# A change to a kernel

A Trainium2 kernel in raw Bass. Each change is traced through the code before it is run; then its result is given, and at the end why.

## The inputs

From the reference program:

~~~python
kernel_name = 'mk_conv_preact_d2_conv_nchw64_25e247'
~~~

The reference program's inputs, by name, type and shape:

~~~text
x: float32 [16, 64, 112, 112]
L0_conv_conv_w: float32 [4, 64, 64, 3, 3]
L0_conv_att_w1: float32 [16, 64]
L0_conv_att_w2: float32 [4, 16]
L1_conv_w1: float32 [2, 4, 16, 16]
L1_conv_w2: float32 [2, 4, 16, 16]
L1_conv_b1: float32 [2, 4, 16]
L1_conv_b2: float32 [2, 4, 16]
~~~

## The kernel

This version passes the check below. Parts that the changes do not touch are left out, as marked.

~~~python
import concourse.bass as bass
from concourse import mybir
from contextlib import ExitStack
import numpy as np
B, C, H, W = 16, 64, 112, 112
NEXP = 4
HID = 16
HW = H * W
PC = 32
UNITS = C // PC
TURN = 4
HALF = H // 2
GROUP_N = 2 * HW
WP = W + 2
ROWS = 8
NCONV = H // ROWS
TAPS = 9 * C
NS1 = PC // 2
JG = 2
NG = W // (4 * JG)
NB = 3
ZW = NB * H
RW = NB * HALF
EG = 4
NE = PC // EG
CH = 8
NCH = HALF // CH
CK = CH * W
RG = 4
NR = PC // 2 // RG
RB = NB * 64
TLC = 8
NTL = PC // TLC
LW = 128
SPILL = LW - W
S5 = 5.0
EPS = 1e-5
def _constants():
# ... lines 39 to 45 left out
    def matrix(f):
        n, p = H, (len(f) - 1) // 2
        m = np.zeros((n, n))
        for o in range(n):
            for t, v in enumerate(f):
                k = o + t - p
                k = -1 - k if k < 0 else (2 * n - 1 - k if k >= n else k)
                m[k, o] += v
        return m
    H0, H1, G0, G1 = (matrix(f) for f in (h0, h1, g0, g1))
    P = H0 @ G0
    def split(m):
        hi = m.astype(np.float16)
        return hi, (m - hi.astype(np.float64)).astype(np.float16)
# ... lines 60 to 91 left out
    c["m1s"] = np.concatenate([np.repeat(np.tile(m1[hp].reshape(2, 4), (PC, 1)), PC, 1) for hp in (0, 1)], 1)
    c["m1s"] = np.tile(c["m1s"], (2, 1)).astype(np.float32)
# ... lines 94 to 106 left out
    c["gsel"] = np.tile(gs, (1, UNITS))
    c["half"] = np.full((128, 1), -0.5, np.float32)
    return c, dict(mix=float(h0.sum() * h1.sum()), hh=float(h1.sum() ** 2), low=float((h0.sum() * g0.sum()) ** 2))
CONSTS, SUMS = _constants()
def dynconv_dtcwt_kernel(nc, A, out):
    fp32, fp16 = mybir.dt.float32, mybir.dt.float16
    ALU, ACT, AX = mybir.AluOpType, mybir.ActivationFunctionType, mybir.AxisListType
    ctx = ExitStack()
    with ctx:
        def sb(name, shape, dt):
            return ctx.enter_context(nc.sbuf_tensor(name, shape, dt))
# ... lines 118 to 124 left out
        m2w = sb("m2w", [128, UNITS, 2, 128], fp16)
# ... lines 126 to 134 left out
        T = sb("T", [H, 2, 2, W // 2, PC, 2], fp16)
# ... lines 136 to 138 left out
        TL = TLw[:, :, 0:PC * W].rearrange("p a (c w) -> p a c w", w=W)
        Y2w = sb("Y2", [128, 4 * PC * W + SPILL], fp16)
        Y2 = Y2w[:, 0:4 * PC * W].rearrange("p (a b c w) -> p a b c w", a=2, b=2, c=PC)
        x0 = Y2w[:].bitcast(fp32)[:, 0:HALF * W]
        Y1w = sb("Y1", [128, 2 * PC * W + SPILL], fp16)
        Y1 = Y1w[:, 0:2 * PC * W].rearrange("p (a c w) -> p a c w", a=2, c=PC)
        squares = Y1w[0:W, :].bitcast(fp32)
        sq = squares[:, 0:2 * ROWS * C].rearrange("p (s n) -> p s n", s=2)
        acc = squares[:, 2 * ROWS * C:3 * ROWS * C]
        ZN, RN = 2 * JG * ZW, 2 * JG * NB * HALF
        zr = sb("zr", [128, ZN + RN], fp32)
        Z = zr[:, 0:ZN].bitcast(fp16).rearrange("p (s d j n) -> p s d j n", s=2, d=2, j=JG)
        rt = zr[:, ZN:ZN + RN].rearrange("p (j b i) -> p j b i", j=2 * JG, b=NB)
        cw = zr[:, 0:(NEXP - 1) * TAPS]
        R = sb("R", [128, 2, 2, 2 * JG, RB], fp16)
        lt = sb("lt", [H, RG, H], fp32)
        RP = sb("RP", [H, 2, PC // 2, H], fp16)
        Iw = sb("I", [W, 2, 4 * EG * H + SPILL], fp16)
        bias_parts = Iw[0:64, 0, 0:4 * EG * H].rearrange("p (g h) -> p g h", h=H)
        I = Iw[:, :, 0:4 * EG * H].rearrange("p s (a c l h) -> p s a c l h", a=2, c=EG, l=2)
        O = sb("O", [H, 2, EG, W], fp32)
        wc = sb("wc", [128, TAPS], fp32)
# ... lines 161 to 178 left out
        LOG, MX, NMX, SUM, RSUM, EXPD, AW = (sm[:, 10:14], sm[:, 14:15], sm[:, 15:16], sm[:, 16:17], sm[:, 17:18],
                                             sm[:, 20:24], sm[:, 24:28])
        TM = sm[:, 9:10]
        PS = ctx.enter_context(nc.psum_tensor("PS", [128, 8, 512], fp32))
        names = """weights_in stats_in consts_in bst_done pads setup_chain bias_image bias_hi bias_rest bias_lo bias_rows chunk_norm chunk_hi chunk_lo
            a_chain groups pow0 att1 logits expd
            conv_done x1_lo sq_done acc_done x1_last x1_sum sums_done group_sums m0_diag g_chain pow1 scale_row
            shift_sums s1_done t_hi t_lo s2_done z_hi z_lo m1_done r_full r_hi r_lo m2_full m2_done y2_hi y_hi y_lo
            rp_full rp_hi rp_lo tl_done i1_done i_hi i_lo f_done o_ready""".split()
        S = {n: ctx.enter_context(nc.semaphore(n)) for n in names}
        xc_in = [ctx.enter_context(nc.semaphore(f"xc_in{s}")) for s in range(2)]
        xs_in = [ctx.enter_context(nc.semaphore(f"xs_in{s}")) for s in range(2)]
        cw_in = ctx.enter_context(nc.semaphore("cw_in"))
        x0_in = [ctx.enter_context(nc.semaphore(f"x0_in{q}")) for q in range(NCH)]
        o_out = [ctx.enter_context(nc.semaphore(f"o_out{s}")) for s in range(2)]
        block = ctx.enter_context(nc.Block())
        def bands(slot, part):
            return R[:, slot, part, :, :].rearrange("p j (b n) -> p j b n", b=NB)[:, :, :, 0:HALF]
        xin = A["x"].rearrange("b c (f n) -> b f c n", f=2)
        outv = out.rearrange("b c h w -> b h c w")
        A_MOMENTS, A_VARIANCE, A_POOLED, A_HIDDEN, A_LOGITS, A_LINKS = 2, 6, 8, 9, 12, 22
        G_SUMS, G_POW, G_SCALES, G_BIAS, G_ROWS, G_LINKS, N_SETUP = 1, 5, 9, 11, 13, 15, 6
        S1_BANKS, I_BANKS, F_BANKS = (2, 3, 4, 6), (0, 2), (4, 5)
        NEXT_BANKS = (7, 6)
        Y_BANKS, Y_FIRST = ((4, 7), (5, 6)), 3
        Z_BANKS, Z_SECOND = 0, 6
        SPLIT = NE // 2
        RP_STEPS, TL_FIRST = (4, 7, 10, 12), 3
        XS_CHUNKS = (NCH - NCH // 2, NCH // 2)
        def y_banks(g):
            return Y_BANKS[g % 2 if g >= Y_FIRST else 0]
        def next_steps(e):
            return range(2 * e + 1 + (e > 3), 2 * e + 3 + (e >= 3))
        def pairs(first, last, body, unroll=2, skip=0):
            for t in range(skip, (last - first) // unroll):
                for o in range(unroll):
                    body(t * unroll + (first + o), o, t)
        def straight(first, last, body, unroll=2):
            for i in range(first, last):
                body(i, (i - first) % unroll, (i - first) // unroll)
        @block.sync
        def _(sp):
            def load_chunk(n, q):
                for f in range(2):
                    c0 = (q % NCH) * CK
                    sp.dma_start(xc[64 * f:64 * f + 64, q % 2, :],
                                 xin[bass.ds(n, 1), f, :, c0:c0 + CK].rearrange("a c n -> (a c) n"))\
                      .then_inc(xc_in[q % 2], 16)
            def first_loads_of(n, nn):
                for q in range(2):
                    sp.wait_ge(S["chunk_lo"], nn * NCH - 1 + q)
                    sp.nop(nofuse=True)
                    load_chunk(n, q)
            def measure_loads(n, nn):
                for q in range(2, NCH + 2):
                    sp.wait_ge(S["bst_done"], nn * 2 * NCH + 2 * (q - 1))
                    sp.nop(nofuse=True)
                    load_chunk(n, q)
            def stack_rows(q):
                for part in range(2):
                    for f in range(2):
                        r0 = 1 + f * HALF + q * CH
                        sp.dma_start(xs[64 * part:64 * part + 64, r0:r0 + CH, :],
                                     xring[64 * f:64 * f + 64, q % 2, part, :, :]).then_inc(xs_in[q % 2], 16)
            def stack_pairs(q):
                for odd in range(2):
                    for f in range(2):
                        m0 = (f * HALF + q * CH) // 2 + 1 - odd
                        sp.dma_start(xp[64 * odd:64 * odd + 64, m0:m0 + CH // 2, :],
                                     xring[64 * f:64 * f + 64, q % 2, 0, 1 - odd:CH:2, :]).then_inc(xs_in[q % 2], 16)
            def load_experts():
                sp.dma_start(cw, A["cw"][:, 0:(NEXP - 1) * TAPS]).then_inc(cw_in, 16)
            def store_and_split(n, u, p, after, later, nn):
                if p == 1:
                    sp.wait_ge(S["m1_done"], (u + 1) * NG)
                    sp.wait_ge(S["r_lo"], (u + 1) * NG)
                    load_experts()
                def store(e):
                    sp.wait_ge(S["o_ready"], u * NE + e + 1)
                    sp.dma_start(outv[bass.ds(n, 1), :, e * EG + p * PC:(e + 1) * EG + p * PC, :].rearrange("a h c w -> (a h) c w"),
                                 O[:, e % 2, :, :]).then_inc(o_out[e % 2], 16)
                store(0)
                for e in range(1, NE):
                    store(e)
                    if p == 1 and e == NE - 2:
                        first_loads_of(later, nn + 1)
                    q = p * SPLIT + (e - 1) // 2
                    if q >= NCH:
                        continue
                    if e % 2:
                        sp.wait_ge(S["chunk_lo"], nn * NCH + q + 1)
                        if q + 2 < NCH:
                            load_chunk(after, NCH + q + 2)
                        stack_rows(q)
                    if e % 2 == 0 or e == NE - 1:
                        stack_pairs(q)
            for s in range(2):
                sp.sem_inc(o_out[s], 16)
            sp.dma_start(xc[:, 0, 0:512], A["m1raw"]).then_inc(S["weights_in"], 16)
            sp.dma_start(rt[:, :, :, :].rearrange("p a b c -> p (a b c)")[:, 0:256], A["m2raw"]).then_inc(S["weights_in"], 16)
            for name in first_loads:
                sp.dma_start(k[name][:], A[name]).then_inc(S["weights_in"], 16)
            for q in range(NCH):
                for f in range(2):
                    sp.dma_start(x0[64 * f:64 * f + 64, q * CK:(q + 1) * CK], xin[0, f, :, q * CK:(q + 1) * CK])\
                      .then_inc(x0_in[q], 16)
            for name in stat_loads:
                sp.dma_start(k[name][:], A[name]).then_inc(S["stats_in"], 16)
            for name in late_loads:
# ... lines 288 to 313 left out
        def _(pe):
            mm = nc.tensor.matmul
            HI_LO = ((0, 0), (0, 1), (1, 0))
            def x1_channel(part, ch):
                return x1w[0:W, bass.ds((part * C + ch) * H, LW)]
            def group_moments(nn):
                pe.wait_ge(S["a_chain"], nn * A_LINKS + A_MOMENTS)
                mm(PS[:, 5, 0:2], k["selg"][:], sm[:, 0:2], start=True, stop=True)
                mm(PS[:, 5, 2:3], k["selc"][:], sm[:, 0:1], start=True, stop=True).then_inc(S["groups"], 1)
            def attention_hidden(nn):
                pe.wait_ge(S["a_chain"], nn * A_LINKS + A_POOLED)
                pe.nop(nofuse=True)
                mm(PS[0:HID, 5, 4:5], k["aw1"][:], POOL[0:C, :], start=True, stop=True).then_inc(S["att1"], 1)
            def attention_logits(nn):
                pe.wait_ge(S["a_chain"], nn * A_LINKS + A_HIDDEN)
                mm(PS[:, 5, 8:8 + NEXP], hb, k["aw2"][:], start=True, stop=True).then_inc(S["logits"], 1)
# ... lines 330 to 358 left out
            def row_step(u, g, used=None, banks=Z_BANKS, lo_wait=None):
# ... lines 360 to 362 left out
                for part in range(2):
                    if part and lo_wait is not None:
                        pe.wait_ge(S["t_lo"], lo_wait)
                    for jp in range(JG):
# ... lines 367 to 376 left out
            def mix1(u, p, g, slot, reuse):
                pe.wait_ge(S["z_hi"], u * NG + g + 1)
                if reuse:
                    pe.wait_ge(S["r_full"], u * NG + g)
                for n, (dpart, wpart, hp) in enumerate((d, w, q) for d, w in HI_LO for q in range(2)):
                    if n == 4:
                        pe.wait_ge(S["z_lo"], u * NG + g + 1)
                    for jj in range(2):
                        r = slice(64 * jj, 64 * jj + 64)
                        mv = Z[r, slot, dpart, :, :].rearrange("p j (b q i) -> p j b q i", b=NB, q=2)[:, :, :, hp, :]
                        i = mm(PS[:, 2 + jj, 0:JG * RW], m1w[r, p, hp, wpart, :], mv, start=(n == 0), stop=(n == 5))
                i.then_inc(S["m1_done"], 1)
            def mix2(u, p, g, slot):
                banks = y_banks(g)
                pe.wait_ge(S["r_hi"], u * NG + g + 1)
                if g != 0 and g != Y_FIRST:
                    used = g - 1 if g < Y_FIRST else g - 2
                    pe.wait_ge(S["y_hi"], u * NG + used + 1)
                    pe.wait_ge(S["y_lo"], u * NG + used + 1)
                def halves(dpart, wpart):
                    for jj in range(2 * JG):
                        o1 = PS[:, banks[1], 0:256].rearrange("p (c w) -> p c w", w=4 * JG)[:, :, 2 * jj:2 * jj + 2]
                        for hp in range(2):
                            i = mm(o1[64 * hp:64 * hp + 64], R[:, slot, dpart, jj, 0:64], m2w[:, p, wpart, 64 * hp:64 * hp + 64],
                                   start=(jj == 0 and dpart + wpart == 0), stop=(jj == 2 * JG - 1 and dpart == 1),
                                   skip_group_check=True)
                    return i
                def full(dpart, wpart):
                    for jj in range(2 * JG):
                        o2 = PS[:, banks[0], :].rearrange("p (q w) -> p q w", w=4 * JG)[:, :, 2 * jj:2 * jj + 2]
                        i = mm(o2, R[:, slot, dpart, jj, 64:192], m2w[:, p, wpart, :],
                               start=(jj == 0 and dpart + wpart == 0), stop=(jj == 2 * JG - 1 and dpart == 1),
                               skip_group_check=True)
                    return i
                full(0, 0)
                full(0, 1)
                pe.wait_ge(S["r_lo"], u * NG + g + 1)
                i = full(1, 0)
                i.then_inc(S["m2_full"], 1)
# ... lines 416 to 419 left out
            def rows_low(u, e):
                if e >= 2:
                    pe.wait_ge(S["i_hi"], u * NE + e - 1)
                    pe.wait_ge(S["i_lo"], u * NE + e - 1)
                if e % (NE // NR) == 0:
                    pe.wait_ge(S["rp_hi"], u * NR + e // (NE // NR) + 1)
                    pe.wait_ge(S["rp_lo"], u * NR + e // (NE // NR) + 1)
                for c in range(EG):
                    a, ch = 224 * (c % 2), e * EG + c
                    for n, (dpart, f) in enumerate(HI_LO):
                        mm(PS[:, I_BANKS[e % 2] + c // 2, a:a + 112], TLw[:, dpart, bass.ds(ch * W, LW)], RP[:, f, ch // 2, :],
                           start=(c % 2 == 0 and n == 0), stop=False, skip_group_check=True)
# ... lines 432 to 444 left out
            def cols_residual(u, p, e):
                if e >= 2:
                    pe.wait_ge(S["o_ready"], u * NE + e - 1)
                bank = F_BANKS[e % 2]
                for c in range(EG):
                    ch = p * PC + e * EG + c
                    mm(PS[:, bank, 112 * c:112 * c + 112], x1w[:, bass.ds(ch * H, LW)], k["irest"][:], start=(c == 0), stop=False,
                       skip_group_check=True)
                    mm(PS[:, bank, 112 * c:112 * c + 112], x1_channel(1, ch), k["irest"][0:W, :], start=False, stop=False,
                       skip_group_check=True)
            def cols_bands(u, e):
                pe.wait_ge(S["i_hi"], u * NE + e + 1)
                pe.wait_ge(S["i_lo"], u * NE + e + 1)
                for c in range(EG):
                    for dpart, band, f in ((0, 0, 0), (0, 0, 112), (1, 0, 0), (0, 1, 224), (1, 1, 224)):
                        n0 = ((dpart * EG + c) * 2 + band) * H
                        i = mm(PS[:, F_BANKS[e % 2], 112 * c:112 * c + 112], Iw[:, e % 2, n0:n0 + LW],
                               k["icol"][:, f:f + 112], start=False,
                               stop=(band == 1 and dpart == 1 and c == EG - 1), skip_group_check=True)
                i.then_inc(S["f_done"], 1)
            def shift_sums(nn):
                pe.wait_ge(S["g_chain"], nn * G_LINKS + G_SCALES)
                for p in range(UNITS):
                    for n, (dpart, wpart, hp) in enumerate((d, w, q) for d, w in HI_LO for q in range(2)):
                        i = mm(PS[:, 5, 2 * C + p:2 * C + p + 1], m1w[0:64, p, hp, wpart, :], shift16[0:64, dpart, p:p + 1],
                               start=(n == 0), stop=(n == 5), skip_group_check=True)
                i.then_inc(S["shift_sums"], 1)
            def mixing(u, p, sums, early, between, small_read):
                if p == 0:
                    sums()
                    pe.wait_ge(S["t_hi"], (u + 1) * NS1)
                    row_step(u, 0, lo_wait=(u + 1) * NS1)
                row_step(u, 1, banks=Z_SECOND)
                mix1(u, p, 0, 0, False)
                row_step(u, 2, 1)
                mix1(u, p, 1, 1, True)
                early()
                for g in range(3, NG):
                    row_step(u, g, g)
                    if g - 3 == Y_FIRST:
                        small_read()
                    mix2(u, p, g - 3, (g - 3) % 2)
                    if g - 3 == 1:
                        between()
                    mix1(u, p, g - 1, (g - 1) % 2, True)
                mix2(u, p, NG - 3, (NG - 3) % 2)
                mix1(u, p, NG - 1, (NG - 1) % 2, True)
                pe.wait_ge(S["tl_done"], (u + 1) * NTL)
                pe.wait_ge(S["z_lo"], (u + 1) * NG)
                rows_low(u, 0)
                mix2(u, p, NG - 2, 0)
                mix2(u, p, NG - 1, 1)
                pe.wait_ge(S["r_full"], (u + 1) * NG)
                rows_low(u, 1)
                pe.wait_ge(S["y_hi"], u * NG + NG - 1)
                pe.wait_ge(S["y_lo"], u * NG + NG - 1)
                pe.wait_ge(S["bias_rows"], 16 * 4 * EG)
                cols_residual(u, p, 0)
                if p == 0:
                    column_step(u + 1, 1, 0, NEXT_BANKS[0], 0)
# ... lines 505 to 535 left out
            def chunk_in(n, q):
                pe.wait_ge(xs_in[q % 2], n * (128 * XS_CHUNKS[q % 2]) + 128 * (q // 2 + 1))
            def first_bank(n):
                pe.wait_ge(S["a_chain"], (n + 1) * A_LINKS)
                chunk_in(n, 0)
                chunk_in(n, 1)
                conv_bank(0, 0)
# ... lines 543 to 557 left out
                def conv(kk, o, t):
                    pe.wait_ge(S["x1_sum"], b * NCONV + kk - 1)
                    conv_bank(kk, o)
# ... lines 561 to 586 left out
                def scale_row():
                    pe.wait_ge(S["g_chain"], b * G_LINKS + G_ROWS)
                    mm(PS[:, 5, C:2 * C], ones32[0:C, :], gd[:, :, :].rearrange("p a g -> p (a g)"), start=True,
                       stop=True).then_inc(S["scale_row"], 1)
                def next_moments():
                    pe.wait_ge(S["g_chain"], (b + 1) * G_LINKS)
                    group_moments(b + 1)
# ... lines 594 to 606 left out
        def _(act):
            copy = nc.scalar.copy
            def conv(b, kk, slot, reuse, last=False):
                act.wait_ge(S["conv_done"], b * NCONV + kk + 1)
                hi = copy(x1[:, 0, :, bass.ds(kk * ROWS, ROWS)], PS[0:W, 6 + slot, :].rearrange("p (r c) -> p c r", r=ROWS))
                if last:
                    hi.then_inc(S["x1_last"], 1)
                    act.wait_ge(S["x1_lo"], (b + 1) * NCONV)
                if reuse:
                    act.wait_ge(S["acc_done"], b * NCONV + kk - 1)
                nc.scalar.activation(sq[:, slot, :], PS[0:W, 6 + slot, :], ACT.Square).then_inc(S["sq_done"], 1)
            def t_hi(u, s, bank):
                act.wait_ge(S["s1_done"], u * NS1 + s + 1)
                copy(T[:, 0, :, :, bass.ds(s * 2, 2), :].rearrange("p l v c q -> p (l v) (c q)"),
                     PS[0:H, bank, 0:448].rearrange("p (n m) -> p n m", m=4)).then_inc(S["t_hi"], 1)
            def z_hi(u, p, g, slot, reuse=True, banks=Z_BANKS):
                act.wait_ge(S["s2_done"], u * NG + g + 1)
                if reuse:
                    act.wait_ge(S["m1_done"], u * NG + g - 1)
                nc.scalar.activation(Z[:, slot, 0, :, :], PS[:, banks:banks + JG, 0:ZW], ACT.Copy,
                                     scale=scol[:, p:p + 1]).then_inc(S["z_hi"], 1)
            def r_full(u, p, g, reuse=True):
                act.wait_ge(S["m1_done"], u * NG + g + 1)
                if reuse:
                    act.wait_ge(S["r_lo"], u * NG + g)
                for i, c0, c1 in ((0, 0, 2 * HALF), (1, 2 * HALF, NB * HALF)):
                    ins = nc.scalar.activation(rt[:, :, :, :].rearrange("p (j q) b i -> p q j (b i)", j=JG)[:, :, :, c0:c1],
                                               PS[:, 2:4, 0:JG * RW].rearrange("p q (j n) -> p q j n", j=JG)[:, :, :, c0:c1],
                                               ACT.Relu, bias=b1s[:, i, p:p + 1])
                ins.then_inc(S["r_full"], 1)
            def y_hi(u, g, banks):
                act.wait_ge(S["m2_full"], u * NG + g + 1)
                w = bass.ds(g * (4 * JG), 4 * JG)
                copy(Y2[:, 0, :, :, w], PS[:, banks[0], :].rearrange("p (q c w) -> p q c w", q=2, w=4 * JG))\
                    .then_inc(S["y2_hi"], 1)
                act.wait_ge(S["m2_done"], u * NG + g + 1)
                copy(Y1[:, 0, :, w], PS[:, banks[1], 0:256].rearrange("p (c w) -> p c w", w=4 * JG))\
                    .then_inc(S["y_hi"], 1)
            def rp_hi(u, r):
                act.wait_ge(S["rp_full"], u * NR + r + 1)
                copy(RP[:, 0, bass.ds(r * RG, RG), :].rearrange("p g h -> p (g h)"), lt[:].rearrange("p g h -> p (g h)"))\
                    .then_inc(S["rp_hi"], 1)
            def i_hi(u, e):
                act.wait_ge(S["i1_done"], u * NE + e + 1)
                if e >= 2:
                    act.wait_ge(S["f_done"], u * NE + e - 1)
                copy(I[:, e % 2, 0, :, :, :].rearrange("p (a c) l h -> p a (c l h)", a=2),
                     PS[0:W, I_BANKS[e % 2]:I_BANKS[e % 2] + 2, 0:448])\
                    .then_inc(S["i_hi"], 1)
            def ring_hi(nn, q, slot, source, stacked):
                act.wait_ge(S["chunk_norm"], nn * NCH + q + 1)
                if stacked is not None:
                    act.wait_ge(xs_in[slot], (nn * XS_CHUNKS[slot] + stacked) * 128)
                copy(xring[:, slot, 0, :, 1:1 + W], source.rearrange("p (r w) -> p r w", r=CH))\
                    .then_inc(S["chunk_hi"], 1)
            def mixing(u, p, biased):
                z_hi(u, p, 0, 0, False)
                z_hi(u, p, 1, 1, False, Z_SECOND)
                if p == 0:
                    biased()
                r_full(u, p, 0, False)
                for g in range(2, NG):
                    z_hi(u, p, g, g % 2)
                    if g >= 3:
                        y_hi(u, g - 3, y_banks(g - 3))
                    r_full(u, p, g - 1)
                    if g - 1 in RP_STEPS:
                        rp_hi(u, RP_STEPS.index(g - 1))
                y_hi(u, NG - 3, y_banks(NG - 3))
                r_full(u, p, NG - 1)
                y_hi(u, NG - 2, y_banks(NG - 2))
                y_hi(u, NG - 1, y_banks(NG - 1))
                if p == 0:
                    t_hi(u + 1, 0, NEXT_BANKS[0])
            def inverse(u, p, nn, small):
                i_hi(u, 0)
                for e in range(NE - 1):
                    if p == 0:
                        for s in next_steps(e)[:2]:
                            t_hi(u + 1, s, NEXT_BANKS[s % 2])
                    i_hi(u, e + 1)
                    if p == 0:
                        for s in next_steps(e)[2:]:
                            t_hi(u + 1, s, NEXT_BANKS[s % 2])
                    q = p * SPLIT + e // 2
                    if e % 2 == 0 and q < NCH:
                        ring_hi(nn, q, q % 2, xc[:, (q + 1) % 2, :], q // 2 if q >= 2 else None)
                    if e == 0:
                        small()
            def expo(nn):
                act.wait_ge(S["a_chain"], nn * A_LINKS + A_LOGITS)
                nc.scalar.activation(EXPD, LOG, ACT.Exp, bias=NMX, accum_out=SUM).then_inc(S["expd"], 1)
            act.wait_ge(S["bias_image"], 1)
            copy(bias_parts, bias).then_inc(S["bias_hi"], 1)
            act.wait_ge(S["bias_rest"], 1)
            copy(bias_parts[32:64], bias[32:64]).then_inc(S["bias_lo"], 1)
            act.wait_ge(S["pads"], 1)
            for q in range(NCH):
                ring_hi(0, q, q % 2, x0[:, q * CK:(q + 1) * CK], q // 2 if q >= 2 else None)
                if q == 1:
                    expo(0)
            act.wait_ge(S["consts_in"], 16 * len(late_loads))
            conv(0, 0, 0, False)
            with act.Fori(0, B) as b:
                conv(b, 1, 1, False)
                pairs(2, NCONV - 2, lambda kk, o, t: conv(b, kk, o, True))
# ... lines 713 to 715 left out
                for s in range(NS1):
                    t_hi(u0, s, S1_BANKS[s % 4])
                act.wait_ge(S["g_chain"], b * G_LINKS + G_SCALES)
                mixing(u0, 0, lambda: act.wait_ge(S["g_chain"], b * G_LINKS + G_BIAS))
                inverse(u0, 0, b + 1, lambda: None)
                mixing(u1, 1, None)
# ... lines 722 to 724 left out
        def _(dve):
            v = nc.vector
            def tt(o, a, b_, op):
                return v.tensor_tensor(o, a, b_, op)
            def chain(name, per, nn):
                state = [0]
                def link(build):
                    if state[0]:
                        dve.wait_ge(S[name], nn * per + state[0])
                    state[0] += 1
                    build().then_inc(S[name], 1)
                def last():
                    assert state[0] == per
                    dve.wait_ge(S[name], (nn + 1) * per)
                    dve.nop(nofuse=True)
                link.last, link.state = last, state
                return link
            def measure(nn, g, slot, half, count):
                if half == 0:
                    dve.wait_ge(xc_in[slot], ((nn - 1) * NCH + count) * 32)
                v.bn_stats(bst[:, bass.ds(g, 1), :].rearrange("p a n -> p (a n)"),
                           xc[:, slot, half * (CK // 2):(half + 1) * (CK // 2)]).then_inc(S["bst_done"], 1)
            def normalise(nn, slot, count):
                dve.wait_ge(xc_in[slot], ((nn - 1) * NCH + count) * 32)
                v.tensor_scalar(xc[:, slot, :], xc[:, slot, :], GM, RS, ALU.subtract, ALU.mult)\
                    .then_inc(S["chunk_norm"], 1)
            def moments(nn, link):
                dve.wait_ge(S["bst_done"], (nn + 1) * 2 * NCH)
                dve.nop(nofuse=True)
                link(lambda: v.bn_aggr(sm[:, 0:2], bst[:, :, :].rearrange("p a n -> p (a n)")))
                link(lambda: v.scalar_tensor_tensor(EX2, MEAN, MEAN, EX2, ALU.mult, ALU.add))
            def variance(nn, link):
                dve.wait_ge(S["groups"], nn + 1)
                link(lambda: v.tensor_copy(sm[:, 2:5], PS[:, 5, 0:3]))
                link(lambda: v.scalar_tensor_tensor(TM, GM, GM, GE2, ALU.mult, ALU.subtract))
                link(lambda: v.tensor_scalar(TM, TM, -1.0, 0.0, ALU.mult, ALU.max))
                link(lambda: v.tensor_scalar_add(VAR, TM, EPS))
            def pooled(nn, link):
                dve.wait_ge(S["pow0"], nn + 1)
                link(lambda: tt(SD, VAR, RS, ALU.mult))
                link(lambda: v.tensor_scalar(POOL, CM, GM, RS, ALU.subtract, ALU.mult))
            def hidden(nn, link):
                dve.wait_ge(S["att1"], nn + 1)
                link(lambda: v.tensor_scalar(hb, PS[0:HID, 5, 4:5].to_broadcast([HID, 128]), 0.0, None, ALU.max))
            def logits(nn, link):
                dve.wait_ge(S["logits"], nn + 1)
                link(lambda: v.tensor_copy(LOG, PS[:, 5, 8:8 + NEXP]))
                link(lambda: v.reduce_max(MX, LOG, AX.X))
                link(lambda: v.tensor_scalar_mul(NMX, MX, -1.0))
# ... lines 774 to 779 left out
                def expert(e):
                    if e == NEXP - 1:
                        link(lambda: v.tensor_scalar(wc[:], cw_last[:], AW[:, e:e + 1], None, ALU.mult))
                    else:
                        link(lambda: v.scalar_tensor_tensor(wc[:], cw[:, e * TAPS:(e + 1) * TAPS], AW[:, e:e + 1], wc[:],
                                                            ALU.mult, ALU.add))
# ... lines 786 to 797 left out
            def gn1_steps(b, link):
                MU, SQ, VR, RSTD, SHIFT = (gcol[:, i, :] for i in range(5))
# ... lines 800 to 824 left out
            def gn1_bias(b, link):
                dve.wait_ge(S["shift_sums"], b + 1)
                for i, band in enumerate(("mix", "hh")):
                    link(lambda: v.scalar_tensor_tensor(b1s[:, i, :], PS[:, 5, 2 * C:2 * C + UNITS], -SUMS[band], k["b1"][:],
                                                        ALU.mult, ALU.add))
                assert link.state[0] == G_BIAS
            def gn1_columns(link):
                sel = k["gsel"][:].rearrange("p (u g) -> p u g", u=UNITS)
                for i in range(2):
                    link(lambda: tt(gd[:, i, :].rearrange("p (u g) -> p u g", u=UNITS), sel,
                                    gcol[0:C, 3 + i, :].unsqueeze(2).to_broadcast([C, UNITS, PC // 2]), ALU.mult))
                assert link.state[0] == G_ROWS
            def gn1_rows(b, link):
                dve.wait_ge(S["scale_row"], b + 1)
                link(lambda: v.tensor_copy(gst[:, :, :].rearrange("p a g -> p (a g)"), PS[:, 5, C:2 * C]))
                link(lambda: v.scalar_tensor_tensor(crow[:].rearrange("p (g c) -> p g c", c=2),
                                                    gst[:, 1, :].unsqueeze(2).to_broadcast([128, C // 2, 2]), -SUMS["low"],
                                                    PS[:, 5, 0:C].rearrange("p (g c) -> p g c", c=2), ALU.mult, ALU.add))
            def conv(b, kk, slot, last=False):
                if last:
                    dve.wait_ge(S["x1_last"], b + 1)
                else:
                    dve.wait_ge(S["sq_done"], b * NCONV + kk + 1)
                r = bass.ds(kk * ROWS, ROWS)
                tt(x1[:, 1, :, r], PS[0:W, 6 + slot, :].rearrange("p (r c) -> p c r", r=ROWS), x1[:, 0, :, r],
                   ALU.subtract).then_inc(S["x1_lo"], 1)
                if last:
                    dve.wait_ge(S["sq_done"], (b + 1) * NCONV)
                v.tensor_reduce(bank_sum[:, slot, :], PS[0:W, 6 + slot, :].rearrange("p (r c) -> p c r", r=ROWS), AX.X, ALU.add)\
                    .then_inc(S["x1_sum"], 1)
            def t_lo(u, s, bank):
                dve.wait_ge(S["t_hi"], u * NS1 + s + 1)
                hi, lo = (T[:, i, :, :, bass.ds(s * 2, 2), :].rearrange("p l v c q -> p (l v) (c q)") for i in range(2))
                tt(lo, PS[0:H, bank, 0:448].rearrange("p (n m) -> p n m", m=4), hi, ALU.subtract)\
                    .then_inc(S["t_lo"], 1)
            def z_lo(u, p, g, slot, banks=Z_BANKS):
                dve.wait_ge(S["z_hi"], u * NG + g + 1)
                v.scalar_tensor_tensor(Z[:, slot, 1, :, :], PS[:, banks:banks + JG, 0:ZW], scol[:, p:p + 1],
                                       Z[:, slot, 0, :, :], ALU.mult, ALU.subtract).then_inc(S["z_lo"], 1)
            def r_hi(u, g, slot, reuse=True):
                dve.wait_ge(S["r_full"], u * NG + g + 1)
                if reuse:
                    dve.wait_ge(S["m2_done"], u * NG + g - 1)
                v.tensor_copy(bands(slot, 0), rt[:, :, :, :]).then_inc(S["r_hi"], 1)
            def y_lo(u, g, banks):
                dve.wait_ge(S["y2_hi"], u * NG + g + 1)
                w = bass.ds(g * (4 * JG), 4 * JG)
                hi, lo = (Y2[:, i, :, :, w] for i in range(2))
                tt(lo, PS[:, banks[0], :].rearrange("p (q c w) -> p q c w", q=2, w=4 * JG), hi, ALU.subtract)
                dve.wait_ge(S["y_hi"], u * NG + g + 1)
                hi, lo = (Y1[:, i, :, w] for i in range(2))
                tt(lo, PS[:, banks[1], 0:256].rearrange("p (c w) -> p c w", w=4 * JG), hi, ALU.subtract)\
                    .then_inc(S["y_lo"], 1)
            def rp_full(u, p, r, reuse=True):
                if reuse:
                    dve.wait_ge(S["rp_lo"], u * NR + r)
                g0 = r * RG + p * (PC // 2)
                tt(lt[:], k["lowf"][:].unsqueeze(1).to_broadcast([H, RG, H]),
                   gst[0:H, 0, bass.ds(g0, RG)].unsqueeze(2).to_broadcast([H, RG, H]), ALU.mult)\
                    .then_inc(S["rp_full"], 1)
            def i_lo(u, e):
                dve.wait_ge(S["i_hi"], u * NE + e + 1)
                hi, lo = (I[:, e % 2, i, :, :, :].rearrange("p (a c) l h -> p a (c l h)", a=2) for i in range(2))
                tt(lo, PS[0:W, I_BANKS[e % 2]:I_BANKS[e % 2] + 2, 0:448], hi, ALU.subtract).then_inc(S["i_lo"], 1)
            def output(u, p, e):
                dve.wait_ge(S["f_done"], u * NE + e + 1)
                dve.wait_ge(o_out[e % 2], (u * (NE // 2) + (e // 2 + 1)) * 16)
                c0 = p * PC + e * EG
                v.scalar_tensor_tensor(O[:, e % 2, :, :],
                                       PS[0:H, F_BANKS[e % 2], 0:EG * W].rearrange("p (c w) -> p c w", c=EG),
                                       1.0 / (S5 * S5), crow[0:H, c0:c0 + EG].unsqueeze(2).to_broadcast([H, EG, W]),
                                       ALU.mult, ALU.add).then_inc(S["o_ready"], 1)
            def mixing(u, p, scales, between):
                scales[0]()
                if p == 0:
                    z_lo(u, p, 0, 0)
                z_lo(u, p, 1, 1, Z_SECOND)
                r_hi(u, 0, 0, False)
                for g in range(2, NG):
                    z_lo(u, p, g, g % 2)
                    if g >= 3:
                        y_lo(u, g - 3, y_banks(g - 3))
                    r_hi(u, g - 1, (g - 1) % 2, g > 2)
                    if g == 2:
                        scales[1]()
                    if g == 4:
                        between()
                    if g in RP_STEPS:
                        rp_full(u, p, RP_STEPS.index(g), g > RP_STEPS[0])
                y_lo(u, NG - 3, y_banks(NG - 3))
                r_hi(u, NG - 1, 1)
                dve.wait_ge(S["r_hi"], (u + 1) * NG)
                tt(bands(1, 1), rt[:, :, :, :], bands(1, 0), ALU.subtract).then_inc(S["r_lo"], 1)
                y_lo(u, NG - 2, y_banks(NG - 2))
                y_lo(u, NG - 1, y_banks(NG - 1))
                if p == 0:
                    t_lo(u + 1, 0, NEXT_BANKS[0])
            def inverse(u, p, nn, small):
                small(-1)
                i_lo(u, 0)
                for e in range(NE - 1):
                    q = p * SPLIT + e // 2
                    if e % 2 == 0 and q < NCH:
                        normalise(nn, (q + 1) % 2, 4 + (q + 1) // 2)
                    if p == 0:
                        for s in next_steps(e)[:2]:
                            t_lo(u + 1, s, NEXT_BANKS[s % 2])
                    i_lo(u, e + 1)
                    if p == 0:
                        for s in next_steps(e)[2:]:
                            t_lo(u + 1, s, NEXT_BANKS[s % 2])
                    output(u, p, e)
                    small(e)
                if p == 0:
# ... lines 939 to 941 left out
            v.memset(x1w[96:128, C * H:C * H + SPILL], 0.0)
            v.memset(ones32[:], 1.0)
            n_setup = [0]
            def slink(ins):
                n_setup[0] += 1
                ins.then_inc(S["setup_chain"], 1)
                dve.wait_ge(S["setup_chain"], n_setup[0])
            dve.wait_ge(S["weights_in"], 16 * (len(first_loads) + 2))
            raw = xc[:, 0, 0:512].rearrange("p (u n) -> p u n", u=UNITS)
            raw2 = rt[:, :, :, :].rearrange("p a b c -> p (a b c)")[:, 0:256].rearrange("p (u n) -> p u n", u=UNITS)
            tt(bias, k["b2u"][:].unsqueeze(1).to_broadcast([64, C // EG, H]),
               k["b2"][:].unsqueeze(2).to_broadcast([64, C // EG, H]), ALU.mult).then_inc(S["bias_image"], 1)
            for r, signs, w in ((raw, "m1s", [m1w[:, :, :, i, :].rearrange("p u q n -> p (u q) n") for i in range(2)]),
                                (raw2, "m2s", [m2w[:, :, i, :] for i in range(2)])):
                n = k[signs].shape[1]
                slink(tt(r, r, k[signs][:].unsqueeze(1).to_broadcast([128, UNITS, n]), ALU.mult))
                r = r.rearrange("p u (q n) -> p (u q) n", n=128)
                slink(v.tensor_copy(w[0], r))
                slink(tt(w[1], r, w[0], ALU.subtract))
            assert n_setup[0] == N_SETUP
            def setup_attention(link):
                moments(0, link)
                dve.wait_ge(S["bias_hi"], 1)
                tt(bias[32:64], bias[32:64], bias_parts[32:64], ALU.subtract).then_inc(S["bias_rest"], 1)
                variance(0, link)
                pooled(0, link)
                for q in range(NCH):
                    part = x0[:, q * CK:(q + 1) * CK]
                    v.tensor_scalar(part, part, GM, RS, ALU.subtract, ALU.mult).then_inc(S["chunk_norm"], 1)
                hidden(0, link)
                logits(0, link)
# ... lines 973 to 986 left out
                def bank(kk, o, t):
                    if kk:
                        conv(b, kk, o % 2)
                    measure(nn, kk, o // 2, o % 2, t + 1)
# ... lines 991 to 1003 left out
                def rows():
                    gn1_rows(b, glink)
                    glink.last()
                dve.wait_ge(S["g_chain"], b * G_LINKS + G_SCALES)
                def columns():
                    gn1_bias(b, glink)
                    gn1_columns(glink)
                    moments(nn, link)
                mixing(u0, 0, (columns, rows), lambda: variance(nn, link))
                def small0(e):
                    if e == -1:
                        pooled(nn, link)
# ... lines 1016 to 1018 left out
                def small1(e):
                    if e == -1:
                        logits(nn, link)
                    else:
                        if e == 0:
                            steps[0] = kernel_steps(nn, link)
                        next(steps[0], None)
# ... lines 1026 to 1031 left out
        def _(pool):
# ... lines 1033 to 1043 left out
                    pool.wait_ge(S["acc_done"], b * NCONV + kk)
                    v.tensor_tensor(acc, acc, sq[:, slot, :], ALU.add)
                    pool.wait_ge(S["x1_sum"], b * NCONV + kk + 1)
                    v.tensor_tensor(acc_sum[:], acc_sum[:], bank_sum[:, slot, :], ALU.add).then_inc(S["acc_done"], 1)
            def power(done, ready, count, o, a, e):
                pool.wait_ge(S[ready], count)
                v.tensor_tensor(o, a, e, ALU.pow).then_inc(S[done], 1)
            def r_lo(u, g, slot):
                pool.wait_ge(S["r_hi"], u * NG + g + 1)
                v.tensor_tensor(bands(slot, 1), rt[:, :, :, :], bands(slot, 0), ALU.subtract).then_inc(S["r_lo"], 1)
            def ring_lo(nn, q, slot, source):
                pool.wait_ge(S["chunk_hi"], nn * NCH + q + 1)
                v.tensor_tensor(xring[:, slot, 1, :, 1:1 + W], source.rearrange("p (r w) -> p r w", r=CH),
                                xring[:, slot, 0, :, 1:1 + W], ALU.subtract).then_inc(S["chunk_lo"], 1)
            def rp_lo(u, r):
                pool.wait_ge(S["rp_hi"], u * NR + r + 1)
                o = bass.ds(r * RG, RG)
                v.tensor_tensor(RP[:, 1, o, :].rearrange("p g h -> p (g h)"), lt[:].rearrange("p g h -> p (g h)"),
                                RP[:, 0, o, :].rearrange("p g h -> p (g h)"), ALU.subtract).then_inc(S["rp_lo"], 1)
            def low_part(u, n, part):
                pool.wait_ge(S["t_lo"], u * NS1 + (n + 1) * (TLC // 2))
                pool.nop(nofuse=True)
                cs = slice(n * TLC, n * TLC + TLC)
                ins = v.tensor_copy(TL[:, part, cs, :].rearrange("p c (v q) -> p c v q", q=2),
                                    T[:, part, 0, :, cs, :].rearrange("p v c q -> p c v q"))
                if part:
                    ins.then_inc(S["tl_done"], 1)
            def low_copy(u, n):
                low_part(u, n, 0)
                low_part(u, n, 1)
            def ring_chunk(nn, q):
                ring_lo(nn, q, q % 2, xc[:, (q + 1) % 2, :])
            def next_low(u, nn):
                for n in range(NTL):
                    ring_chunk(nn, n)
                    pool.wait_ge(S["i1_done"], u * NE + (n + 1) * (TLC // EG))
                    low_copy(u + 1, n)
            def mixing(u, p, after):
                r_lo(u, 0, 0)
                for g in range(2, NG):
                    r_lo(u, g - 1, (g - 1) % 2)
                    if g - 1 in RP_STEPS:
                        rp_lo(u, RP_STEPS.index(g - 1))
                    if p == 0 and TL_FIRST <= g < TL_FIRST + 2 * NTL:
                        low_part(u, (g - TL_FIRST) // 2, (g - TL_FIRST) % 2)
                    if g == 5:
                        after()
            v.memset(xs[:, 0, :], 0.0)
            v.memset(xsw[:, (H + 1) * WP:], 0.0)
            v.memset(xp[:, 0, :], 0.0)
            v.memset(xpw[:, (H // 2) * WP:], 0.0)
# ... lines 1095 to 1100 left out
            for col in (0, W + 1):
                for slot in range(2):
                    ins = v.memset(xring[:, slot, :, :, col].rearrange("p a r -> p (a r)"), 0.0)
            ins.then_inc(S["pads"], 1)
            v.memset(R[:, 0, :, :, :].rearrange("p b c d -> p (b c d)"), 0.0)
            v.memset(R[:, 1, :, :, :].rearrange("p b c d -> p (b c d)"), 0.0).then_inc(S["pads"], 1)
# ... lines 1107 to 1120 left out
def _layout(a):
# ... lines 1122 to 1140 left out
    d["b1"] = np.stack([np.tile(b1.reshape(2, C)[:, u * PC:(u + 1) * PC].reshape(-1), 2) for u in range(UNITS)], 1)
# ... lines 1142 to 1144 left out
def kernel(**inputs):
    import concourse.bacc as _bacc
    from concourse.bass_utils import run_bass_kernel_spmd as _run
    nc = _bacc.Bacc("TRN2", target_bir_lowering=False, num_devices=1, dynamic_dma_scratch_size=2048)
    arrays = _layout({n: np.asarray(v) for n, v in inputs.items()})
    aps = {n: nc.dram_tensor(f"in_{n}", a.shape, mybir.dt.from_np(a.dtype), kind="ExternalInput").ap()
           for n, a in arrays.items()}
    out = nc.dram_tensor("out", (B, C, H, W), mybir.dt.float32, kind="ExternalOutput").ap()
    dynconv_dtcwt_kernel(nc, aps, out)
    r = _run(nc, [{f"in_{n}": a for n, a in arrays.items()}], core_ids=[0])
    return r.results[0]["out"]
~~~

## The check

Each version is built for the chip and then run in the instruction-level simulator with its race detector on. The run must end, and the outputs must be finite and agree with the reference within bounds. A version can fail by a data race, a semaphore race, a deadlock, NaN or inf, wrong values, a read of memory that it has not written, or a refusal by the build. The simulator fills memory that was never written with NaN and refuses most reads of bytes that still belong to an earlier tile. The race detector takes semaphore waits and drains, with what follows from them, as order. Queue order serves between TensorE's matmuls and transposes, except in the row-tile case below; on another engine it does not order a compute instruction's write after an earlier compute instruction's read, whatever the distance. It also counts as data races, when nothing orders them, two engines on one PSUM bank and 32-partition quadrant, reads included; two matmuls from different row tiles of one tiling mode into one bank and quadrant; and two Pool instructions in which different Q7 cores both read or both write the same 16 partitions, the cores being counted from each operand's start partition. A wait on an engine's compute instruction covers its earlier compute instructions. Most reads of SBUF or PSUM bytes last written under another tensor's name are refused, padding included.

## Change 1, to the kernel above

~~~diff
--- before.py
+++ after.py
@@ -146,9 +146,10 @@
         sq = squares[:, 0:2 * ROWS * C].rearrange("p (s n) -> p s n", s=2)
         acc = squares[:, 2 * ROWS * C:3 * ROWS * C]
         ZN, RN = 2 * JG * ZW, 2 * JG * NB * HALF
-        zr = sb("zr", [128, ZN + RN], fp32)
+        zr = sb("zr", [128, ZN + 2 * RN], fp32)
         Z = zr[:, 0:ZN].bitcast(fp16).rearrange("p (s d j n) -> p s d j n", s=2, d=2, j=JG)
-        rt = zr[:, ZN:ZN + RN].rearrange("p (j b i) -> p j b i", j=2 * JG, b=NB)
+        rt = zr[:, ZN:ZN + 2 * RN].rearrange("p (s j b i) -> p s j b i", s=2, j=2 * JG, b=NB)
+        raw2 = zr[:, ZN:ZN + 256]
         cw = zr[:, 0:(NEXP - 1) * TAPS]
         R = sb("R", [128, 2, 2, 2 * JG, RB], fp16)
         lt = sb("lt", [H, RG, H], fp32)
@@ -203,7 +204,8 @@
         Y_BANKS, Y_FIRST = ((4, 7), (5, 6)), 3
         Z_BANKS, Z_SECOND = 0, 6
         SPLIT = NE // 2
-        RP_STEPS, TL_FIRST = (4, 7, 10, 12), 3
+        RP_STEPS, TL_FIRST = (9, 11), 3
+        RP_LATER = {0: (0, 2), 1: (0, 3), 2: (1, 0), 3: (1, 1), 4: (1, 2), 6: (1, 3)}
         XS_CHUNKS = (NCH - NCH // 2, NCH // 2)
         def y_banks(g):
             return Y_BANKS[g % 2 if g >= Y_FIRST else 0]
@@ -275,7 +277,7 @@
             for s in range(2):
                 sp.sem_inc(o_out[s], 16)
             sp.dma_start(xc[:, 0, 0:512], A["m1raw"]).then_inc(S["weights_in"], 16)
-            sp.dma_start(rt[:, :, :, :].rearrange("p a b c -> p (a b c)")[:, 0:256], A["m2raw"]).then_inc(S["weights_in"], 16)
+            sp.dma_start(raw2, A["m2raw"]).then_inc(S["weights_in"], 16)
             for name in first_loads:
                 sp.dma_start(k[name][:], A[name]).then_inc(S["weights_in"], 16)
             for q in range(NCH):
@@ -628,9 +630,9 @@
             def r_full(u, p, g, reuse=True):
                 act.wait_ge(S["m1_done"], u * NG + g + 1)
                 if reuse:
-                    act.wait_ge(S["r_lo"], u * NG + g)
+                    act.wait_ge(S["r_lo"], u * NG + g - 1)
                 for i, c0, c1 in ((0, 0, 2 * HALF), (1, 2 * HALF, NB * HALF)):
-                    ins = nc.scalar.activation(rt[:, :, :, :].rearrange("p (j q) b i -> p q j (b i)", j=JG)[:, :, :, c0:c1],
+                    ins = nc.scalar.activation(rt[:, g % 2, :, :, :].rearrange("p (j q) b i -> p q j (b i)", j=JG)[:, :, :, c0:c1],
                                                PS[:, 2:4, 0:JG * RW].rearrange("p q (j n) -> p q j n", j=JG)[:, :, :, c0:c1],
                                                ACT.Relu, bias=b1s[:, i, p:p + 1])
                 ins.then_inc(S["r_full"], 1)
@@ -670,7 +672,7 @@
                     if g >= 3:
                         y_hi(u, g - 3, y_banks(g - 3))
                     r_full(u, p, g - 1)
-                    if g - 1 in RP_STEPS:
+                    if p == 0 and g - 1 in RP_STEPS:
                         rp_hi(u, RP_STEPS.index(g - 1))
                 y_hi(u, NG - 3, y_banks(NG - 3))
                 r_full(u, p, NG - 1)
@@ -691,6 +693,9 @@
                     q = p * SPLIT + e // 2
                     if e % 2 == 0 and q < NCH:
                         ring_hi(nn, q, q % 2, xc[:, (q + 1) % 2, :], q // 2 if q >= 2 else None)
+                    if p == 0 and e in RP_LATER:
+                        later, r = RP_LATER[e]
+                        rp_hi(u + later, r)
                     if e == 0:
                         small()
             def expo(nn):
@@ -865,7 +870,7 @@
                 dve.wait_ge(S["r_full"], u * NG + g + 1)
                 if reuse:
                     dve.wait_ge(S["m2_done"], u * NG + g - 1)
-                v.tensor_copy(bands(slot, 0), rt[:, :, :, :]).then_inc(S["r_hi"], 1)
+                v.tensor_copy(bands(slot, 0), rt[:, slot, :, :, :]).then_inc(S["r_hi"], 1)
             def y_lo(u, g, banks):
                 dve.wait_ge(S["y2_hi"], u * NG + g + 1)
                 w = bass.ds(g * (4 * JG), 4 * JG)
@@ -909,12 +914,12 @@
                         scales[1]()
                     if g == 4:
                         between()
-                    if g in RP_STEPS:
+                    if p == 0 and g in RP_STEPS:
                         rp_full(u, p, RP_STEPS.index(g), g > RP_STEPS[0])
                 y_lo(u, NG - 3, y_banks(NG - 3))
                 r_hi(u, NG - 1, 1)
                 dve.wait_ge(S["r_hi"], (u + 1) * NG)
-                tt(bands(1, 1), rt[:, :, :, :], bands(1, 0), ALU.subtract).then_inc(S["r_lo"], 1)
+                tt(bands(1, 1), rt[:, 1, :, :, :], bands(1, 0), ALU.subtract).then_inc(S["r_lo"], 1)
                 y_lo(u, NG - 2, y_banks(NG - 2))
                 y_lo(u, NG - 1, y_banks(NG - 1))
                 if p == 0:
@@ -926,6 +931,9 @@
                     q = p * SPLIT + e // 2
                     if e % 2 == 0 and q < NCH:
                         normalise(nn, (q + 1) % 2, 4 + (q + 1) // 2)
+                    if p == 0 and e in RP_LATER:
+                        later, r = RP_LATER[e]
+                        rp_full(u + later, later, r)
                     if p == 0:
                         for s in next_steps(e)[:2]:
                             t_lo(u + 1, s, NEXT_BANKS[s % 2])
@@ -948,11 +956,10 @@
                 dve.wait_ge(S["setup_chain"], n_setup[0])
             dve.wait_ge(S["weights_in"], 16 * (len(first_loads) + 2))
             raw = xc[:, 0, 0:512].rearrange("p (u n) -> p u n", u=UNITS)
-            raw2 = rt[:, :, :, :].rearrange("p a b c -> p (a b c)")[:, 0:256].rearrange("p (u n) -> p u n", u=UNITS)
             tt(bias, k["b2u"][:].unsqueeze(1).to_broadcast([64, C // EG, H]),
                k["b2"][:].unsqueeze(2).to_broadcast([64, C // EG, H]), ALU.mult).then_inc(S["bias_image"], 1)
             for r, signs, w in ((raw, "m1s", [m1w[:, :, :, i, :].rearrange("p u q n -> p (u q) n") for i in range(2)]),
-                                (raw2, "m2s", [m2w[:, :, i, :] for i in range(2)])):
+                                (raw2.rearrange("p (u n) -> p u n", u=UNITS), "m2s", [m2w[:, :, i, :] for i in range(2)])):
                 n = k[signs].shape[1]
                 slink(tt(r, r, k[signs][:].unsqueeze(1).to_broadcast([128, UNITS, n]), ALU.mult))
                 r = r.rearrange("p u (q n) -> p (u q) n", n=128)
@@ -1050,7 +1057,7 @@
                 v.tensor_tensor(o, a, e, ALU.pow).then_inc(S[done], 1)
             def r_lo(u, g, slot):
                 pool.wait_ge(S["r_hi"], u * NG + g + 1)
-                v.tensor_tensor(bands(slot, 1), rt[:, :, :, :], bands(slot, 0), ALU.subtract).then_inc(S["r_lo"], 1)
+                v.tensor_tensor(bands(slot, 1), rt[:, slot, :, :, :], bands(slot, 0), ALU.subtract).then_inc(S["r_lo"], 1)
             def ring_lo(nn, q, slot, source):
                 pool.wait_ge(S["chunk_hi"], nn * NCH + q + 1)
                 v.tensor_tensor(xring[:, slot, 1, :, 1:1 + W], source.rearrange("p (r w) -> p r w", r=CH),
@@ -1076,13 +1083,19 @@
             def next_low(u, nn):
                 for n in range(NTL):
                     ring_chunk(nn, n)
+                    if 2 * n in RP_LATER:
+                        later, r = RP_LATER[2 * n]
+                        rp_lo(u + later, r)
                     pool.wait_ge(S["i1_done"], u * NE + (n + 1) * (TLC // EG))
                     low_copy(u + 1, n)
+                    if 2 * n + 1 in RP_LATER:
+                        later, r = RP_LATER[2 * n + 1]
+                        rp_lo(u + later, r)
             def mixing(u, p, after):
                 r_lo(u, 0, 0)
                 for g in range(2, NG):
                     r_lo(u, g - 1, (g - 1) % 2)
-                    if g - 1 in RP_STEPS:
+                    if p == 0 and g - 1 in RP_STEPS:
                         rp_lo(u, RP_STEPS.index(g - 1))
                     if p == 0 and TL_FIRST <= g < TL_FIRST + 2 * NTL:
                         low_part(u, (g - TL_FIRST) // 2, (g - TL_FIRST) % 2)
~~~

### Trace

1. The hunks, in order.
- `zr` grows by one RN. `rt` gains a leading slot dimension of 2, and `raw2` becomes a named view of `zr[:, ZN:ZN + 256]`.
- `RP_STEPS` goes from four steps to (9, 11). `RP_LATER` maps inverse step e to (unit offset, r).
- The setup DMA writes `raw2` by its new name.
- `r_full` waits for `r_lo` at u*NG+g-1 instead of u*NG+g, and writes `rt[:, g % 2]`.
- ACT `mixing` calls `rp_hi` only for p == 0. ACT `inverse` adds `rp_hi` from `RP_LATER`.
- `r_hi` and the final DVE subtract read a slot of `rt`.
- DVE `mixing` and `inverse` get the matching `rp_full` calls.
- The setup loop uses the new `raw2`.
- Pool `r_lo` reads a slot. `next_low` and Pool `mixing` get the `rp_lo` calls.

2. Sizes. JG=2, NB=3, HALF=56, H=112, so ZN = 2·2·336 = 1344 and RN = 4·168 = 672. `zr` goes from 2016 to 2688 fp32, which is 2688 bytes more per partition. Other allocations are partly left out, so no total can be formed. `rt` occupies columns 1344..2687, inside the tensor.

3. Aliases. `cw` is columns 0..1727, so it covers Z and the first 384 columns of slot 0, the same bytes as before. `load_experts` waits for `m1_done` and `r_lo` at (u+1)*NG. `raw2` is columns 1344..1599, where the old view lay, and the DMA writes it before the `weights_in` wait. It is one tensor name, `zr`, throughout. This closes.

4. Does slot reuse in `rt` hold? `r_full(g)` overwrites what `r_full(g-2)` wrote. Its readers are `r_hi(g-2)` and `r_lo(g-2)`. The wait is for `r_lo` at u*NG+g-1, that is, steps 0..g-2. For g=2 the value is 1 (step 0). For g=7 it is 6 (steps 0..5). For g=13 it is 12 (steps 0..11). Each `r_lo` itself waits for its `r_hi`. The data in `rt` is protected.

5. Operand shapes. `rt[:, g % 2, :, :, :]` is [128,4,3,56], and the rearrange over (j q) is as before. `bands(slot, 0)` is [128,4,3,56]. NG-1 = 13 is odd, so slot 1 in the last subtract is right. Pool reads SBUF only, so this is legal.

6. Who increments `r_lo`? Pool `mixing` issues `r_lo(0)`, then `r_lo(g-1)` for g=2..13, which gives steps 0..12 and 13 increments. The fourteenth is DVE's: `tt(bands(1, 1), rt[:, 1, ...], bands(1, 0), ALU.subtract).then_inc(S["r_lo"], 1)`. So two engines increment one semaphore. Is the DVE increment ordered after Pool's thirteenth?

7. Before the change: `r_full(13)` waited for `r_lo` at u*NG+13, so Pool's step 12 was complete. `r_hi(13)` waited for `r_full`, and DVE's subtract waited for `r_hi` at (u+1)*NG. The chain put DVE's increment last.
After the change: `r_full(13)` waits for only u*NG+12, which covers steps 0..11. That link to step 12 is gone.

8. Does another path supply it? Each dependency of DVE's subtract, in turn:
- `r_hi(13)` waits for `m2_done` at u*NG+12, meaning `mix2` 0..11. `mix2(11)` waits for `r_lo` at u*NG+12, again only steps 0..11.
- `y_lo(11)` waits for ACT's copies of `mix2(11)`.
- `r_full(13)` waits for `m1_done` 14. `mix1(13)` waits for `z_hi`, `z_lo` and `r_full` 13, with nothing from Pool.
- `rp_full` at g=11 waits for `rp_lo` at u*NR+1, which Pool issued at its g=10 trip. Pool's second `rp_lo` comes at g=12, before `r_lo(12)` at g=13.
- `tl_done` comes from Pool's `low_part` at g=3..10, also earlier.
No printed line orders Pool's step 12 before DVE's step 13.

9. Who waits on the value in between? PE runs `mix2(u, p, NG - 2, 0)`, where g=12, with `pe.wait_ge(S["r_lo"], u * NG + g + 1)` = u*NG+13. With Pool at 12 increments, either Pool's step 12 or DVE's step 13 can bring the count to 13. In the second case `full(1, 0)` reads R slot 0 part 1 while Pool is still writing it. Pool's step 12 and DVE's subtract both become ready from `r_hi` values 13 and 14, and Pool's two-input elementwise work is about twice as slow by the Trainium skill's GPSIMD page. The mix-up is therefore possible in time as well as in the order graph. This is a wait that different increments can meet. It occurs first in unit 0 of the first image.

10. The `lt`/`RP` pipeline. Unit 0 `mixing` makes r=0,1. `inverse` e=0,1 make r=2,3. Then e=2,3,4,6 make unit 1's r=0..3. `rp_full` waits for `rp_lo` at (u+later)*4+r, which is 2, 3, 4, 5, 6, 7 in turn for u=0, so `lt` is free each time.
Is `RP` overwritten while being read? At e=2, ACT has passed `i_hi(3)`, so rows e=0,1 are done. At e=3, `i_hi(4)` covers rows 2,3. At e=4, `i_hi(5)` covers rows 4,5. At e=6, `i_hi(7)` covers rows 6,7. This is closed by `act.wait_ge(S["i1_done"], u * NE + e + 1)`.

11. Deadlock in that pipeline? DVE's `rp_full` at e=2 needs `rp_lo` 4, which Pool issues after `low_copy(u+1, 0)`. That needs `t_lo` of steps 0..3 and `i1_done` 2. DVE has issued steps 0..4 by the end of e=1. At e=4 it needs `rp_lo` after `low_copy(u+1, 1)`, thus `t_lo` steps 0..7, and e=3 issues 7..9. `rows_low(u, 4)` and `rows_low(u, 6)` need `rp_lo` 3 and 4, available after n=0. No cycle appears. The inner lines of `column_step` and `rows_high` are left out and are not judged.

12. Weighing. The `rt` slots, `RP` reuse and waits for `lt` hold. The fault is the relaxed `r_lo` wait, which dropped the only order between Pool's thirteenth and DVE's fourteenth increment. The resulting unordered read of R follows from that same ambiguous wait. The forecast is a semaphore race on `r_lo`, met at PE's wait for u*NG+13.

Verdict before the run: it fails with a semaphore race (chance of passing: 5 in 100).

### Result

The version failed with a semaphore race.

~~~text
SemaphoreRace: DVE (I-19364) increments semaphore 142:r_lo from 13 to 14 and is not ordered after PE (I-2420)'s wait for it >= 13, which can be met by Pool (I-20121) (incremented it to 13) and also by this update: on hardware the wait may pass after either.
~~~

## Trying a fix

Steps 7 and 9 found this fault: in the message, DVE's I-19364 raises `r_lo` from 13 to 14, Pool's I-20121 raised it to 13, and PE's I-2420 waits for 13. A DVE wait for Pool's thirteenth increment supplies the order and keeps `r_full` relaxed.

~~~diff
--- before.py
+++ after.py
@@ -920,4 +920,5 @@
                 r_hi(u, NG - 1, 1)
                 dve.wait_ge(S["r_hi"], (u + 1) * NG)
+                dve.wait_ge(S["r_lo"], (u + 1) * NG - 1)
                 tt(bands(1, 1), rt[:, 1, :, :, :], bands(1, 0), ALU.subtract).then_inc(S["r_lo"], 1)
                 y_lo(u, NG - 2, y_banks(NG - 2))
~~~

Before DVE's subtract only Pool can bring `r_lo` to 13 in its unit, so the new wait orders the fourteenth increment after the thirteenth. Pool's step 12 needs `r_hi` 13, which DVE issued earlier, and `rp_hi` 2, which ACT issues before `r_full(13)`, so no cycle appears. No space is added. The remaining risk is a second fault in the moved `RP` steps or in left-out lines that the early stop hid. Chance of passing: 88 in 100.

The patched version passed the check.

The run confirms that the race on `r_lo` is gone and that the moved `RP` steps hide no second failure in the simulator; the patched version was not run on a chip. The patch cures the fault and keeps the relaxed `r_full`. It gives up the overlap of DVE's last subtract, and what follows it on DVE, with Pool's step 12. Restoring `r_full`'s stricter wait at g = 13 alone would also give the order, by step 7; that was not run.

## Why change 1 failed

The rule is that of a wait for at least a count: an increment the wait did not count is safe if ordered after the wait, or after the increments that the wait counted. DVE's was ordered after neither. Before the change, `act.wait_ge(S["r_lo"], u * NG + g)` at g = 13 gave the second order.

A chip could be harmed: PE passing on DVE's count could read `R` slot 0, part 1, while Pool still writes it, giving wrong values; not run.

The trace in hindsight. Steps 6 to 9 decided it. Recounted: NG = 14, NR = 4, NE = 8, `zr` 2688 columns, `cw` 0..1727, `rp_lo` waits 2 to 7, and `t_lo` steps up to 9 by e=3. Step 8 relied on where `m2_done` is incremented, which is left out. Step 11's absence of a cycle also left `column_step` and `rows_high` unjudged; the patched version, which keeps the `RP_LATER` schedule, settles that and the open space total for the build and the simulator.

To carry over. When a wait is relaxed or removed, as here for a buffer's second slot, check every semaphore that more than one engine increments: the old wait may also have been the only order that put one engine's increment after a wait that does not count it, or after the increments that this wait counts.
